# A change to a kernel

A Trainium2 kernel in raw Bass. Each change is traced through the code before it is run; then its result is given, and at the end why.

## The inputs

From the reference program:

~~~python
kernel_name = 'mk_adj_ffn_d1_adj_r2_843f15'
~~~

The reference program's inputs, by name, type and shape:

~~~text
x: float32 [128, 128, 384]
adj: float32 [128, 128, 128]
L0_gnn_Wq: float32 [384, 384]
L0_gnn_Wk: float32 [384, 384]
L0_gnn_Wv: float32 [384, 384]
L0_gnn_bv: float32 [384]
L0_gnn_Wo: float32 [384, 384]
L0_gnn_bo: float32 [384]
L0_ffn_Wqk: float32 [384, 768]
L0_ffn_bqk: float32 [768]
L0_ffn_Wv: float32 [3, 384, 128]
L0_ffn_bv: float32 [3, 128]
L0_ffn_conv_w: float32 [128, 1, 3]
L0_ffn_conv_b: float32 [128]
L0_ffn_glob: float32 [4, 128]
L0_ffn_pos_bias: float32 [64, 64]
L0_ffn_Wg1: float32 [384, 32]
L0_ffn_bg1: float32 [32]
L0_ffn_Wg2: float32 [32, 3]
L0_ffn_bg2: float32 [3]
L0_ffn_Wp: float32 [384, 384]
L0_ffn_bp: float32 [384]
~~~

## The kernel

This version passes the check below. Parts that the changes do not touch are left out, as marked.

~~~python
from contextlib import ExitStack
import concourse.bass as bass
from concourse import mybir
P = 128
ALU = mybir.AluOpType
ACT = mybir.ActivationFunctionType
AXX = mybir.AxisListType.X
F32 = mybir.dt.float32
F32R = mybir.dt.float32r
F16 = mybir.dt.float16
I32 = mybir.dt.int32
NB, T, C = 128, 128, 384
GB = 4
NG = NB // GB
KC = C // P
NH, HD = 12, 32
HPC = P // HD
# ... lines 18 to 24 stand in the diff
QK_SHIFT = 2.0 ** -13
EXP_BITS = 0x7F800000
EXP_ONE = 1 << 23
# ... lines 28 to 30 left out
A_SCALE = float(C) ** -0.5
B_SCALE = float(P) ** -0.5
MASKED = 1.0e30
A_RING, B_RING = 5, 3
EVAC = {"hT": "dve", "qk": "act", "v": "dve", "score": "dve", "turn": "act", "mix": "dve", "proj": "dve"}
# ... lines 36 to 74 stand in the diff
    "pe": """
        A.v.0 A.v.1 A.score.0.0 B.hT.0 B.hT.1 A.score.0.1 B.hT.2 A.score.0.2 A.score.1.0 A.v.2 A.v.3 A.score.1.1
        B.qk.0 B.qk.1 B.v.0 A.score.1.2 B.v.1 A.turn.0.0 B.qk.2 A.turn.0.1 A.turn.0.2 B.v.2 A.score.2.0
        A.score.2.1 A.score.2.2 B.qk.3 A.mix.0 A.turn.1.0 A.turn.1.1 B.qk.4 B.qk.5 A.score.3.0 B.v.3 A.score.3.1
        A.turn.1.2 A.proj.0 A.qk.0 A.mix.1 B.score.0 A.turn.2.0 A.qk.1 A.turn.2.1 A.turn.2.2 B.score.1
        A.score.3.2 A.qk.2 A.qk.3 A.proj.1 A.qk.4 A.qk.5 A.mix.2 B.turn.0 B.turn.1 B.score.2 B.mix.0 B.score.3
        B.mix.1 A.turn.3.0 B.proj.0 A.turn.3.1 B.turn.2 B.proj.1 B.mix.2 A.turn.3.2 A.proj.2 B.turn.3 A.mix.3
        B.proj.2 B.mix.3 A.proj.3 B.proj.3
    """,
# ... lines 84 to 109 stand in the diff
    "pe": """
        A.score.0.0@0 A.score.0.1@0 A.score.0.2@0 B.hT.0@1 B.hT.1@1 B.hT.2@1 A.v.0@0 A.v.1@0 A.score.1.0@0
        A.score.1.1@0 B.qk.0@1 B.v.0@1 B.v.1@1 A.turn.0.0@0 B.qk.1@1 A.score.1.2@0 A.v.2@0 A.turn.0.1@0
        A.score.2.0@0 A.turn.0.2@0 A.mix.0@0 B.v.2@1 A.score.2.1@0 B.v.3@1 A.score.2.2@0 B.qk.2@1 B.qk.3@1
        A.turn.1.0@0 B.qk.4@1 A.score.3.0@0 A.turn.1.1@0 A.turn.1.2@0 A.proj.0@0 B.qk.5@1 A.mix.1@0
# ... lines 115 to 145 left out
    "pool": """
        A.norm.0@0 B.res.0@1 B.res.1@1 B.res.2@1 A.res.0@0 A.norm.1@0 A.res.1@0 A.ln1@0 A.res.2@0 A.res.3@0
        A.norm.2@0 B.res.3@1 B.norm.0@1 A.norm.3@0 A.ln2.0@0 A.ln2.1@0 B.norm.1@1 A.ln2.2@0 A.ln2.3@0 B.norm.2@1
        B.norm.3@1 B.norm.0@0 B.norm.1@0 B.res.0@0 B.norm.2@0 B.norm.3@0 B.res.1@0 B.res.2@0 A.adj@0 B.res.3@0
    """,
    "sp": """
# ... lines 152 to 166 stand in the diff
    program = list(first)
    last = [parse(word) for word in LAST_STEPS.get(engine, "").split()]
    for turn in range(2 if first else 0, NG if last else NG + 2):
        for step in order:
            group = turn - (0 if ahead(step) else 1 if step[0] == "A" else 2)
            if 0 <= group < NG:
                program.append((step, group))
    return program + [(step, NG - 1 - back) for step, back in last]
# ... lines 175 to 186 stand in the diff
            return ctx.enter_context(nc.sbuf_tensor(name, shape, dt))
        def sem(name):
            return ctx.enter_context(nc.semaphore(name))
        bank = {s: [ctx.enter_context(nc.psum_tensor(f"{s}_bank{k}", [P, 512], F32)) for k in range(RING[s])]
                for s in "AB"}
# ... lines 192 to 206 left out
        ident = sb("ident", [P, P])
# ... lines 208 to 218 left out
        conv_in = sb("conv_in", [P, 4])
        conv_neg = sb("conv_neg", [P, 4])
# ... lines 221 to 232 stand in the diff
        V = sb("V", [P, GB, C])
        S = [sb(f"S{k}", [P, NH, T]) for k in range(2)]
        raw_score = sb("raw_score", [P, NH, T])
        PT = [sb(f"PT{k}", [P, HPC * T]) for k in range(KC)]
# ... lines 237 to 240 left out
        mv1 = sb("mv1", [P, GB, 2])
        ve1 = sb("ve1", [P, GB])
        smin = [sb(f"smin{k}", [P, NH]) for k in range(2)]
        smax = [sb(f"smax{k}", [P, NH]) for k in range(2)]
# ... lines 245 to 251 left out
        h2 = sb("h2", [P, GB, C])
# ... lines 253 to 274 left out
        products = {s: sem(f"{s.lower()}_products") for s in ("A", "ahead", "B")}
        evacuated = {(s, e): sem(f"{s.lower()}_{e}_evacuated") for s in ("A", "ahead", "B") for e in ("act", "dve")
                     if (s, e) != ("ahead", "act")}
        hi_ready = {s: sem(f"{s.lower()}_hi_ready") for s in ("A", "ahead", "B")}
        consts_loaded = sem("consts_loaded")
        raw_loaded = [sem(f"raw_loaded{n}") for n in range(8)]
        consts_built, consts_zeroed = sem("consts_built"), sem("consts_zeroed")
        maxima, sums, maxima_turned, tops, tops_spread = (sem(n) for n in (
            "maxima", "sums", "maxima_turned", "tops", "tops_spread"))
        bo_loaded = sem("bo_loaded")
        scale_step, wscale_ready, scales_ready = (sem(n) for n in ("scale_step", "wscale_ready", "scales_ready"))
        qs_stacked, ks_stacked = sem("qs_stacked"), sem("ks_stacked")
        w_hi, w_lo, bias_scaled = sem("w_hi"), sem("w_lo"), sem("bias_scaled")
        w_scaled, w_lo_late = sem("w_scaled"), sem("w_lo_late")
        adj_loaded, adj_scaled, stored = sem("adj_loaded"), sem("adj_scaled"), sem("stored")
        x_loaded = [sem(f"x_loaded{k}") for k in range(2)]
        stats1, moments1, vareps1, rstd1_done, h1_ready = (sem(n) for n in (
# ... lines 292 to 300 stand in the diff
        conv_step, exped2, sums_inverted2, row_factor2, normed2 = (sem(n) for n in (
            "conv_step", "exped2", "sums_inverted2", "row_factor2", "normed2"))
        gate_step, gate_exp = sem("gate_step"), sem("gate_exp")
        program = {e: whole_program(e) for e in ORDER_OF_STEPS}
        def counted(step):
            return "ahead" if ahead(step) else step[0]
# ... lines 307 to 318 left out
        def bank_of(step, g):
            return bank[step[0]][ring_place[step, g] % RING[step[0]]]
        def wait_products(eng, step, g):
            eng.wait_ge(products[counted(step)], product_place[step, g])
        def wait_hi(eng, step, g):
            eng.wait_ge(hi_ready[counted(step)], hi_place[step, g])
        def wait_evacuated(eng, step, g):
            e = evac_engine(step)
            eng.wait_ge(evacuated[counted(step), e], evac_place[e][step, g])
# ... lines 328 to 331 left out
        def following(g):
            return g + 1
        def before(g):
            return g - 1
# ... lines 336 to 347 left out
        rows = [(a_bv, bv_row[:]), (a_bo, bo_row[:]), (b_bv, bvg_row[:, 0:C]), (bg1, bvg_row[:, C:VG]),
# ... lines 349 to 351 left out
        def _(sp):
            sp.dma_start(xin[0][:], dram_group(x, 0)).then_inc(x_loaded[0], 16)
            def load_raw(n):
                src, _, stage, width, _ = raw[n]
                sp.dma_start(staged(stage, width), src).then_inc(raw_loaded[n], 16)
            for n in range(2):
                load_raw(n)
            sp.dma_start(rows[1][1], rows[1][0].unsqueeze(0).broadcast_to([P, C])).then_inc(bo_loaded, 16)
            sp.dma_start(xin[1][:], dram_group(x, 1)).then_inc(x_loaded[1], 16)
            load_raw(2)
            sp.dma_start(adj2[:], dram_group(adj, 0)).then_inc(adj_loaded, 16)
            for n in (3, 4, 5, 6):
                load_raw(n)
            for src, dst in rows[:1] + rows[2:5]:
                sp.dma_start(dst, src.unsqueeze(0).broadcast_to([P, dst.shape[1]])).then_inc(consts_loaded, 16)
            def do(step, g, last):
# ... lines 368 to 392 stand in the diff
                        wait_products(sp, ("A", "score", GB - 1, KC - 1), before(g))
                    src, dst, done = ((q_parts, Qs, qs_stacked), (k_parts, Ks, ks_stacked))[b]
                    heads = dst[:].rearrange("p (c j) t -> p c j t", c=KC)
# ... lines 396 to 400 left out
                if (stage, kind) == ("A", "adj") and not last:
                    wait_evacuated(sp, ("A", "score", GB - 1, KC - 1), g)
                    sp.dma_start(adj2[:], dram_group(adj, following(g))).then_inc(adj_loaded, 16)
                if (stage, kind) == ("B", "proj"):
                    wait_evacuated(sp, step, g)
                    sp.dma_start(out[g * GB + b], x1res[:, b, :]).then_inc(stored, 16)
            groups(sp, "sp", do)
            sp.wait_ge(stored, 16 * NB)
        @block.tensor
        def _(pe):
            pe.wait_ge(consts_built, 1)
            def three_pass(dst, left, right, wait_chunk=None):
                pairs = [(0, 0), (0, 1), (1, 0)]
                for c in range(KC):
                    if wait_chunk:
                        wait_chunk(c)
                    for n, (a, b) in enumerate(pairs):
                        mm = nc.tensor.matmul(dst, left(c)[a], right(c)[b], start=(c == 0 and n == 0),
                                              stop=(c == KC - 1 and n == 2))
                return mm
            def tok(b):
                return slice(b * T, (b + 1) * T)
            def do(step, g, last):
                stage, kind, b, c = step
                if stage == "W":
                    if kind == "warm":
                        for _ in range(WARM[b]):
                            nc.tensor.transpose(bank["B"][2][:, 0:P], ident[:], ident[:])
                        return
                    n = scale_part[b].stop - scale_part[b].start
                    if kind == "turn":
# ... lines 432 to 434 left out
                        nc.tensor.transpose(bank["B"][0][0:n, 0:P], wmax[:, scale_part[b]],
                                            ident[:]).then_inc(maxima_turned, 1)
                    else:
                        pe.wait_ge(tops, b + 1)
                        nc.tensor.matmul(bank["B"][1][:, 0:n], top_col[0:n, b:b + 1].broadcast_to([n, P]),
                                         ident[0:n, 0:n], start=True, stop=True).then_inc(tops_spread, 1)
                    return
                if kind not in EVAC:
                    return
# ... lines 444 to 468 stand in the diff
                            pe.wait_ge(w_lo, 3)
# ... lines 470 to 477 stand in the diff
                            pe.wait_ge(stacked, count(g, 16 * STACK * HPC, 16 * STACK * HPC))
                    for j in range(HPC):
                        mm = nc.tensor.matmul(dst[:, tok(j)], Qs[:, c * HPC + j, tok(b)], Ks[:, c * HPC + j, tok(b)],
                                              start=True, stop=True)
                elif kind == "score":
# ... lines 483 to 485 left out
                    for e in range(NE):
                        mm = nc.tensor.matmul(dst[:, tok(e)], q2[:, e, tok(b)], k2[:, e, tok(b)],
                                              start=True, stop=True)
                elif kind == "turn" and A:
                    pe.wait_ge(normed, count(g, GB * KC, b * KC + c + 1))
                    for j in range(HPC):
                        mm = nc.tensor.transpose(dst[:, tok(j)], S[b % 2][:, c * HPC + j, :], ident[:])
                elif kind == "turn":
                    pe.wait_ge(normed2, count(g, GB, b + 1))
                    for e in range(NE):
                        mm = nc.tensor.transpose(dst[:, tok(e)], S2[b % 2][:, e, :], ident[:])
# ... lines 497 to 511 left out
                elif kind == "proj":
# ... lines 513 to 518 left out
                    L = (oT_hi[b % 2], oT_lo[b % 2]) if A else (yT_hi[b % 2], yT_lo[b % 2])
                    W = WO if A else WP
                    mm = three_pass(dst[:, 0:C], lambda c: [t[:, c, :] for t in L], lambda c: [w[:, c, :] for w in W])
# ... lines 522 to 524 left out
        def _(act):
            def split_hi(n):
# ... lines 527 to 529 left out
                nc.scalar.activation(hi[:], staged(stage, width), ACT.Copy,
                                     scale=wscale[:, col:col + 1]).then_inc(w_hi, 1)
# ... lines 532 to 536 left out
            act.dma_start(bqk_col[:], bqk).then_inc(consts_loaded, 16)
            act.dma_start(conv_in[:, 0:3], conv_w).then_inc(consts_loaded, 16)
            act.dma_start(conv_in[:, 3:4], conv_b).then_inc(consts_loaded, 16)
            act.dma_start(wg2_row[:], wg2.unsqueeze(0).broadcast_to([P, NE, GH])).then_inc(consts_loaded, 16)
            act.dma_start(rows[5][1], rows[5][0].unsqueeze(0).broadcast_to([P, NE])).then_inc(consts_loaded, 16)
            act.wait_ge(consts_built, 1)
            nc.scalar.activation(act_warm[:], ident[:, 0:1], ACT.Exp)
            act.dma_start(staged(V2, VG)[:, :, 0:C], wv2).then_inc(raw_loaded[7], 16)
            act.dma_start(staged(V2, VG)[:, :, C:VG], wg1).then_inc(raw_loaded[7], 16)
# ... lines 546 to 552 stand in the diff
                    weight_sum(b)
                elif stage == "W":
                    wait_evacuated(act, ("A", "qk", 2 * KC - 1, 0), g)
                    heads = Ks[:].rearrange("p (c j) t -> p c j t", c=KC)
                    for n in range(STACK):
# ... lines 558 to 574 stand in the diff
                        act.wait_ge((qs_stacked, ks_stacked)[b // KC], count(g, 16 * STACK * HPC, 0))
                    dst = (q_parts, k_parts)[b // KC][0][:, b % KC, :]
                    nc.scalar.activation(dst, src[:, :], ACT.Copy,
                                         scale=-QK_SHIFT if b < KC else QK_SHIFT).then_inc(hi_ready["ahead"], 1)
                elif kind == "qk":
# ... lines 580 to 584 left out
                    if b == 0:
                        nc.scalar.activation(q2raw[:], src[:, :], ACT.Identity, bias=bqk_col[:, 0:1],
                                             scale=hinv[:, 3:4])
                        ins = nc.scalar.activation(q2[:, 0, :], src[:, :], ACT.Identity, bias=conv_b0[:, 0:1],
                                                   scale=conv_mid[:])
                    elif b < KC:
                        ins = nc.scalar.activation(q2[:, b, :], src[:, :], ACT.Identity, bias=bq_neg[:, b:b + 1],
                                                   scale=q2_unit[:])
                    else:
                        ins = nc.scalar.activation(k2[:, b - KC, :], src[:, :], ACT.Identity, bias=bqk_col[:, b:b + 1],
                                                   scale=hinv[:, 4:5])
# ... lines 596 to 611 left out
                elif kind == "turn":
                    wait_products(act, step, g)
                    dst = PT[c][:, :] if A else PT2[b % 2][:, :]
                    nc.scalar.activation(dst, src[:, 0:dst.shape[1]], ACT.Copy).then_inc(evacuated[stage, "act"], 1)
                elif kind == "mix":
                    wait_products(act, step, g)
                    hi = oT_hi[b % 2] if A else yT_hi[b % 2]
# ... lines 619 to 625 left out
        def _(dve):
            def split_lo(n):
                _, (hi, lo), stage, width, col = raw[n]
                dve.wait_ge(w_hi, n + 1)
                nc.vector.scalar_tensor_tensor(out=lo[:], in0=staged(stage, width), scalar=wscale[:, col:col + 1],
                                               in1=hi[:], op0=ALU.mult, op1=ALU.subtract).then_inc(w_lo, 1)
            k_scale = [0]
            def link_scale(ins):
                ins.then_inc(scale_step, 1)
                k_scale[0] += 1
                dve.wait_ge(scale_step, k_scale[0])
            def weight_max(n):
                _, _, stage, width, col = raw[n]
# ... lines 639 to 650 stand in the diff
                nc.vector.tensor_reduce(top_col[0:n, part:part + 1], bank["B"][0][0:n, 0:P], AXX,
                                        ALU.max).then_inc(tops, 1)
            def weight_scales(part):
# ... lines 654 to 656 left out
                link_scale(nc.vector.tensor_scalar(wtop[:, cols], bank["B"][1][:, 0:n], TINY, None, ALU.max))
                link_scale(nc.vector.tensor_scalar(wexp[:, cols], wtop[:, cols].bitcast(I32), EXP_BITS, None,
                                                   ALU.bitwise_and))
                nc.vector.tensor_scalar(wscale[:, cols].bitcast(I32), wexp[:, cols], -1.0,
                                        float((254 + W_TOP) * EXP_ONE), ALU.mult, ALU.add).then_inc(wscale_ready, 1)
                dve.wait_ge(wscale_ready, part + 1)
            def weight_units(part):
# ... lines 664 to 667 left out
                if part == 0:
# ... lines 669 to 671 left out
                    ins = nc.vector.tensor_scalar(adj_unit[:], s_kk[:], -2.0, None, ALU.mult)
                elif part == 1:
                    ins = nc.vector.tensor_scalar(q2_unit[:], hinv[:, 3:4], -B_SCALE, None, ALU.mult)
                else:
                    ins = nc.vector.tensor_tensor(p_unit[:], winv[:, 6:8], v_inv[:], ALU.mult)
                ins.then_inc(scales_ready, 1)
            def layernorm1(g):
# ... lines 679 to 686 stand in the diff
                dve.wait_ge(stats1, count(g, 1, 1))
                for b in range(GB):
                    ins = nc.vector.bn_aggr(mv1[:, b, :], bn1[:, b, :])
                ins.then_inc(moments1, 1)
            layernorm1(0)
            def scaled_biases():
                dve.wait_ge(scales_ready, 2)
                dve.wait_ge(consts_loaded, 16 * (len(rows) + 3))
# ... lines 695 to 697 left out
                nc.vector.scalar_tensor_tensor(out=conv_b0[:], in0=bqk_col[:, 0:1], scalar=conv_neg[:, 1:2],
                                               in1=conv_neg[:, 3:4], op0=ALU.mult, op1=ALU.add).then_inc(bias_scaled, 1)
                nc.vector.tensor_tensor(conv_mid[:], conv_neg[:, 1:2], hinv[:, 3:4], ALU.mult).then_inc(bias_scaled, 1)
            def value_scales():
                dve.wait_ge(consts_loaded, 16 * (len(rows) + 3))
                for layer, row in enumerate((bv_row, bvg_row)):
                    ins = nc.vector.tensor_reduce(bias_top[:, layer:layer + 1], row[:], AXX, ALU.max,
# ... lines 705 to 721 left out
            def gate(part, g):
# ... lines 723 to 734 left out
                if part == 0:
                    wait_evacuated(dve, ("B", "v", GB - 1, 0), g)
                    link(v.tensor_scalar(g_hid[:], V2[:, :, C:VG], 0.0, None, ALU.max))
                    for e in range(NE):
                        ins = v.tensor_tensor(g_prod[:, e], g_hid[:],
# ... lines 740 to 743 left out
                    ins = v.tensor_reduce(lmax[:], over_e(logit), AXX, ALU.max)
# ... lines 745 to 754 left out
                else:
# ... lines 756 to 760 left out
                    link(v.tensor_reduce(wsum[:], over_e(gates), AXX, ALU.add))
                    link(v.reciprocal(winv[:], wsum[:]))
                    link(v.tensor_tensor(g_w[:], gates[:], each_e(winv), ALU.mult))
# ... lines 764 to 778 stand in the diff
                        weight_scales(b)
                    elif kind == "unit":
                        weight_units(b)
                    elif kind == "values":
                        value_scales()
# ... lines 784 to 797 stand in the diff
                    hi, lo = ((q_parts, k_parts)[b // KC][n][:, b % KC, :] for n in range(2))
                    nc.vector.scalar_tensor_tensor(out=lo, in0=src[:, :], scalar=-QK_SHIFT if b < KC else QK_SHIFT,
                                                   in1=hi, op0=ALU.mult, op1=ALU.subtract).then_inc(freed, 1)
                elif kind == "mix":
                    wait_hi(dve, step, g)
                    hi, lo = (oT_hi[b % 2], oT_lo[b % 2]) if A else (yT_hi[b % 2], yT_lo[b % 2])
                    nc.vector.tensor_tensor(lo[:].rearrange("p c t -> p (c t)"), src[:, 0:C],
                                            hi[:].rearrange("p c t -> p (c t)"),
                                            ALU.subtract).then_inc(freed, 1)
# ... lines 807 to 889 left out
        def _(pool):
# ... lines 891 to 899 left out
            def scale_adj(g):
                pool.wait_ge(adj_loaded, count(g, 16, 16))
# ... lines 902 to 920 stand in the diff
                nc.gpsimd.tensor_scalar(staged(stage, width), staged(stage, width), wscale[:, col:col + 1], 1.0,
                                        ALU.mult, ALU.mult).then_inc(w_scaled, 1)
# ... lines 923 to 929 stand in the diff
                A = stage == "A"
                if kind == "lo":
                    split_lo(b)
                elif stage == "W":
                    pool.wait_ge(scales_ready, 1)
                    scale_adj(0)
                elif kind == "res" and A:
                    if not g == 0:
                        wait_evacuated(pool, ("A", "proj", b, 0), before(g))
                    nc.gpsimd.tensor_tensor(xres[:, b, :], xin[g % 2][:, b, :], bo_row[:], ALU.add).then_inc(xres_ready, 1)
                elif kind == "res":
                    wait_evacuated(pool, ("A", "proj", b, 0), g)
# ... lines 942 to 959 left out
                elif kind == "ln2":
# ... lines 961 to 964 left out
                    nc.gpsimd.tensor_scalar(ve2[:, b:b + 1], mv2[:, b, 1:2], EPS, None, ALU.add).then_inc(vareps2, 1)
# ... lines 966 to 969 left out
                    nc.gpsimd.tensor_scalar(h2[:, b, :], x1[:, b, :], nmean2[:, b:b + 1], rstd2[:, b:b + 1],
                                            ALU.add, ALU.mult).then_inc(h2_ready, 1)
# ... lines 972 to 984 stand in the diff
def kernel(**inputs):
    import numpy as np
    import concourse.bacc as bacc
    from concourse.bass_utils import run_bass_kernel_spmd
    def rows(w):
        w = np.asarray(w)
        return np.ascontiguousarray(w.reshape(w.shape[0] // P, P, w.shape[1]).transpose(1, 0, 2))
    def flat(name):
        return np.ascontiguousarray(np.asarray(inputs[name]).reshape(-1))
    a, f = "L0_gnn_", "L0_ffn_"
# ... lines 995 to 1002 stand in the diff
        "wv": rows(np.asarray(inputs[a + "Wv"]).T),
        "wo": rows(np.asarray(inputs[a + "Wo"]).T),
        "a_bv": flat(a + "bv"),
        "a_bo": flat(a + "bo"),
# ... lines 1007 to 1015 left out
        "b_bp": flat(f + "bp"),
        "conv_w": np.ascontiguousarray(np.asarray(inputs[f + "conv_w"]).reshape(P, 3)),
        "conv_b": np.ascontiguousarray(np.asarray(inputs[f + "conv_b"]).reshape(P, 1)),
    }
# ... lines 1020 to 1026 stand in the diff
~~~

## The check

Each version is built for the chip and then run in the instruction-level simulator with its race detector on. The run must end, and the outputs must be finite and agree with the reference within bounds. A version can fail by a data race, a semaphore race, a deadlock, NaN or inf, wrong values, a read of memory that it has not written, or a refusal by the build. The simulator fills memory that was never written with NaN and refuses most reads of bytes that still belong to an earlier tile.

## Change 1, to the kernel above

~~~diff
--- before.py
+++ after.py
@@ -18,7 +18,6 @@
 STACK = 3
 NE = 3
 GH = 32
-H1_POOL = 2
 VG = C + GH
 EPS = 1e-5
 H_SCALE = 2.0 ** 6
@@ -36,39 +35,42 @@
 RING = {"A": A_RING, "B": B_RING}
 FIRST_STEPS = {
     "pe": """
-        A.hT.0@0 W.turn.0@0 W.spread.0@0 A.hT.1@0 A.hT.2@0 W.warm.1@0 A.qk.0@0 A.qk.1@0 W.turn.1@0 A.qk.2@0
-        A.qk.3@0 W.spread.1@0 A.qk.4@0 A.qk.5@0 W.turn.2@0 A.v.0@0 W.spread.2@0 W.warm.0@0 A.score.0.0@0
-        A.score.0.1@0 A.score.0.2@0 A.v.1@0 A.v.2@0 A.score.1.0@0 A.score.1.1@0 A.v.3@0 A.hT.0@1 A.score.1.2@0
-        A.turn.0.0@0 A.turn.0.1@0 A.score.2.0@0 A.hT.1@1 A.hT.2@1 A.turn.0.2@0 A.score.2.1@0 A.score.2.2@0
-        A.qk.0@1 A.mix.0@0 A.turn.1.0@0 A.qk.1@1 A.turn.1.1@0 A.score.3.0@0 A.score.3.1@0 A.turn.1.2@0 A.qk.2@1
-        A.score.3.2@0 A.qk.3@1 A.mix.1@0 A.turn.2.0@0 A.qk.4@1 A.turn.2.1@0 A.qk.5@1 A.turn.2.2@0 A.proj.0@0
-        A.proj.1@0 A.mix.2@0 A.turn.3.0@0 A.turn.3.1@0 A.turn.3.2@0 A.proj.2@0 A.mix.3@0 A.proj.3@0
+        W.turn.0@0 W.spread.0@0 W.warm.1@0 A.qk.0@0 A.qk.1@0 W.turn.1@0 A.qk.2@0 A.qk.3@0 W.spread.1@0 A.qk.4@0
+        A.qk.5@0 W.turn.2@0 A.v.0@0 W.spread.2@0 W.warm.0@0 A.score.0.0@0 A.score.0.1@0 A.score.0.2@0 A.v.1@0
+        A.v.2@0 A.score.1.0@0 A.score.1.1@0 A.v.3@0 A.score.1.2@0 A.turn.0.0@0 A.turn.0.1@0 A.score.2.0@0
+        A.turn.0.2@0 A.score.2.1@0 A.score.2.2@0 A.qk.0@1 A.mix.0@0 A.turn.1.0@0 A.qk.1@1 A.turn.1.1@0
+        A.score.3.0@0 A.score.3.1@0 A.turn.1.2@0 A.qk.2@1 A.score.3.2@0 A.qk.3@1 A.mix.1@0 A.turn.2.0@0 A.qk.4@1
+        A.turn.2.1@0 A.qk.5@1 A.turn.2.2@0 A.proj.0@0 A.proj.1@0 A.mix.2@0 A.turn.3.0@0 A.turn.3.1@0
+        A.turn.3.2@0 A.proj.2@0 A.mix.3@0 A.proj.3@0
     """,
     "act": """
-        A.hT.0@0 W.hi.0@0 A.hT.1@0 W.hi.1@0 A.hT.2@0 W.sum.5@0 W.sum.4@0 A.qk.0@0 A.qk.1@0 W.sum.3@0 A.qk.2@0
-        A.qk.3@0 W.sum.6@0 A.qk.4@0 A.qk.5@0 W.hi.2@0 W.stack.1@0 A.score.0.0@0 A.score.0.1@0 A.score.0.2@0
-        W.hi.3@0 A.hT.0@1 A.score.1.0@0 W.hi.4@0 A.score.1.1@0 A.score.1.2@0 A.hT.1@1 A.turn.0.0@0 W.hi.5@0
-        A.turn.0.1@0 A.hT.2@1 A.score.2.0@0 A.turn.0.2@0 W.hi.6@0 A.score.2.1@0 A.mix.0@0 A.qk.0@1 A.turn.1.0@0
-        A.qk.1@1 A.turn.1.1@0 W.hi.7@0 A.turn.1.2@0 A.score.2.2@0 A.qk.2@1 A.score.3.0@0 A.score.3.1@0 A.mix.1@0
-        A.qk.3@1 A.turn.2.0@0 A.qk.4@1 A.score.3.2@0 A.turn.2.1@0 A.turn.2.2@0 A.qk.5@1 A.mix.2@0 A.turn.3.0@0
-        A.turn.3.1@0 A.turn.3.2@0 A.mix.3@0
+        A.hT.0@0 W.hi.0@0 A.hT.1@0 W.hi.1@0 A.hT.2@0 A.hT.3@0 W.sum.5@0 W.sum.4@0 A.qk.0@0 A.qk.1@0 W.sum.3@0
+        A.qk.2@0 A.qk.3@0 W.sum.6@0 A.qk.4@0 A.qk.5@0 W.hi.2@0 W.stack.1@0 A.score.0.0@0 A.score.0.1@0
+        A.score.0.2@0 W.hi.3@0 A.hT.0@1 A.score.1.0@0 W.hi.4@0 A.score.1.1@0 A.score.1.2@0 A.hT.1@1 A.turn.0.0@0
+        W.hi.5@0 A.turn.0.1@0 A.hT.2@1 A.hT.3@1 A.score.2.0@0 A.turn.0.2@0 W.hi.6@0 A.score.2.1@0 A.mix.0@0
+        A.qk.0@1 A.turn.1.0@0 A.qk.1@1 A.turn.1.1@0 W.hi.7@0 A.turn.1.2@0 A.score.2.2@0 A.qk.2@1 A.score.3.0@0
+        A.score.3.1@0 A.mix.1@0 A.qk.3@1 A.turn.2.0@0 A.qk.4@1 A.score.3.2@0 A.turn.2.1@0 A.turn.2.2@0 A.qk.5@1
+        A.mix.2@0 A.turn.3.0@0 A.turn.3.1@0 A.turn.3.2@0 A.mix.3@0
     """,
     "dve": """
-        W.max.0@0 W.share.0@0 W.max.1@0 W.top.0@0 W.scale.0@0 W.max.2@0 W.lo.0@0 A.hT.0@0 A.hT.1@0 A.hT.2@0
-        W.max.7@0 W.unit.0@0 A.qk.0@0 W.lo.1@0 A.qk.1@0 A.qk.2@0 W.top.1@0 W.scale.1@0 W.unit.1@0 A.qk.3@0
-        A.qk.4@0 A.qk.5@0 A.ln1@0 W.lo.2@0 W.top.2@0 W.values.0@0 W.scale.2@0 A.score.0.0@0 A.v.0@0
+        W.max.0@0 W.max.1@0 W.top.0@0 W.scale.0@0 W.max.2@0 W.lo.0@0 A.hT.0@0 A.hT.1@0 A.hT.2@0
+        A.hT.3@0 W.max.7@0 W.unit.0@0 A.qk.0@0 W.lo.1@0 A.qk.1@0 A.qk.2@0 W.top.1@0 W.scale.1@0 W.unit.1@0
+        A.qk.3@0 A.qk.4@0 A.qk.5@0 A.ln1@0 W.lo.2@0 W.top.2@0 W.values.0@0 W.scale.2@0 A.score.0.0@0 A.v.0@0
         A.score.0.1@0 A.v.1@0 A.score.0.2@0 A.v.2@0 A.smax.0@0 A.score.1.0@0 A.norm.0@0 A.hT.0@1 A.score.1.1@0
-        A.score.1.2@0 A.v.3@0 W.bias.0@0 A.smax.1@0 A.norm.1@0 A.hT.1@1 A.score.2.0@0 A.hT.2@1 A.score.2.1@0
-        A.score.2.2@0 W.lo.3@0 W.unit.2@0 A.mix.0@0 A.qk.0@1 A.qk.1@1 A.smax.2@0 A.score.3.0@0 A.norm.2@0
-        A.score.3.1@0 A.qk.2@1 A.score.3.2@0 A.qk.3@1 A.mix.1@0 A.qk.4@1 A.smax.3@0 A.norm.3@0 A.proj.0@0
-        A.qk.5@1 A.proj.1@0 A.ln2.0@0 A.mix.2@0 A.ln2.1@0 A.proj.2@0 A.ln2.2@0 A.mix.3@0 A.proj.3@0 A.ln2.3@0
+        A.score.1.2@0 A.v.3@0 W.bias.0@0 A.smax.1@0 A.norm.1@0 A.hT.1@1 A.score.2.0@0 A.hT.2@1 A.hT.3@1
+        A.score.2.1@0 A.score.2.2@0 W.lo.3@0 W.unit.2@0 A.mix.0@0 A.qk.0@1 A.qk.1@1 A.smax.2@0 A.score.3.0@0
+        A.norm.2@0 A.score.3.1@0 A.qk.2@1 A.score.3.2@0 A.qk.3@1 A.mix.1@0 A.qk.4@1 A.smax.3@0 A.norm.3@0
+        A.proj.0@0 A.qk.5@1 A.proj.1@0 A.ln2.0@0 A.mix.2@0 A.ln2.1@0 A.proj.2@0 A.ln2.2@0 A.mix.3@0 A.proj.3@0
+        A.ln2.3@0
     """,
     "pool": """
-        A.res.0@0 A.ln1@0 A.h1@1 W.adj.0@0 A.res.1@0 A.res.2@0 A.norm.0@0 A.res.3@0 W.lo.4@0 A.norm.1@0 W.lo.5@0
-        W.lo.6@0 A.norm.2@0 W.lo.7@0 A.norm.3@0 A.adj@0 A.ln2.0@0 A.ln2.1@0 A.ln2.2@0 A.ln2.3@0
+        A.res.0@0 A.ln1@0 A.h1.0@1 A.h1.1@1 W.adj.0@0 A.res.1@0 A.res.2@0 A.norm.0@0 A.h1.2@1 A.res.3@0 W.lo.4@0
+        A.norm.1@0 A.h1.3@1 W.lo.5@0 W.lo.6@0 A.norm.2@0 W.lo.7@0 A.norm.3@0 A.adj@0 A.ln2.0@0 A.ln2.1@0
+        A.ln2.2@0 A.ln2.3@0
     """,
     "sp": """
-        A.stack.0@0 A.stack.1@0 A.adj@0 A.res@0 A.stack.0@1 A.stack.1@1 A.xT@1
+        A.hT.0@0 A.hT.1@0 A.hT.2@0 A.hT.3@0 A.stack.0@0 A.stack.1@0 A.adj@0 A.res@0 A.hT.0@1 A.hT.1@1 A.hT.2@1
+        A.hT.3@1 A.stack.0@1 A.stack.1@1
     """,
 }
 ORDER_OF_STEPS = {
@@ -84,26 +86,27 @@
     "act": """
         B.hT.0 B.hT.1 A.score.0.0 B.hT.2 A.score.0.1 A.score.0.2 B.qk.0 B.qk.1 A.score.1.0 A.score.1.1
         A.score.1.2 A.turn.0.0 A.turn.0.1 A.turn.0.2 B.qk.2 A.score.2.0 B.qk.3 A.turn.1.0 A.hT.0 A.mix.0 A.hT.1
-        A.turn.1.1 A.hT.2 B.qk.4 A.score.2.1 B.qk.5 A.score.2.2 A.turn.1.2 A.qk.0 A.mix.1 A.score.3.0 A.qk.1
-        A.turn.2.0 A.turn.2.1 A.turn.2.2 A.score.3.1 B.gate.0 A.score.3.2 B.score.0 A.qk.2 B.gate.1 B.score.1
-        B.turn.0 A.mix.2 B.turn.1 A.qk.3 B.mix.0 B.score.2 A.qk.4 B.mix.1 A.qk.5 B.turn.2 B.score.3 A.turn.3.0
-        A.turn.3.1 B.mix.2 A.turn.3.2 A.mix.3 B.turn.3 B.mix.3
+        A.turn.1.1 A.hT.2 A.hT.3 B.qk.4 A.score.2.1 B.qk.5 A.score.2.2 A.turn.1.2 A.qk.0 A.mix.1 A.score.3.0
+        A.qk.1 A.turn.2.0 A.turn.2.1 A.turn.2.2 A.score.3.1 B.gate.0 A.score.3.2 B.score.0 A.qk.2 B.gate.1
+        B.score.1 B.turn.0 A.mix.2 B.turn.1 A.qk.3 B.mix.0 B.score.2 A.qk.4 B.mix.1 A.qk.5 B.turn.2 B.score.3
+        A.turn.3.0 A.turn.3.1 B.mix.2 A.turn.3.2 A.mix.3 B.turn.3 B.mix.3
     """,
     "dve": """
         A.ln1 A.v.0 A.v.1 A.score.0.0 A.score.0.1 B.hT.0 B.hT.1 A.score.0.2 B.hT.2 A.smax.0 A.norm.0 A.v.2 A.v.3
         A.score.1.0 A.score.1.1 A.score.1.2 B.v.0 A.smax.1 B.v.1 A.norm.1 B.conv A.score.2.0 A.score.2.1
-        A.score.2.2 A.hm.0 B.v.2 A.hm.1 A.hm.2 A.hT.0 A.mix.0 A.smax.2 A.hT.1 A.hT.2 B.v.3 A.score.3.0 A.proj.0
-        A.norm.2 A.score.3.1 A.qk.0 A.mix.1 B.gate.0 B.score.0 A.qk.1 A.score.3.2 B.gate.1 B.score.1 B.gate.2
-        B.norm.0 A.qk.2 B.norm.1 A.smax.3 A.norm.3 B.score.2 A.qk.3 B.mix.0 A.proj.1 B.norm.2 B.score.3 B.mix.1
-        B.proj.0 A.qk.4 A.mix.2 A.qk.5 B.norm.3 B.proj.1 A.ln2.0 B.mix.2 A.ln2.1 A.proj.2 A.mix.3 A.ln2.2
-        B.mix.3 B.proj.2 A.proj.3 A.ln2.3 B.proj.3
+        A.score.2.2 B.v.2 A.hT.0 A.mix.0 A.smax.2 A.hT.1 A.hT.2 A.hT.3 B.v.3 A.score.3.0 A.proj.0 A.norm.2
+        A.score.3.1 A.qk.0 A.mix.1 B.gate.0 B.score.0 A.qk.1 A.score.3.2 B.gate.1 B.score.1 B.gate.2 B.norm.0
+        A.qk.2 B.norm.1 A.smax.3 A.norm.3 B.score.2 A.qk.3 B.mix.0 A.proj.1 B.norm.2 B.score.3 B.mix.1 B.proj.0
+        A.qk.4 A.mix.2 A.qk.5 B.norm.3 B.proj.1 A.ln2.0 B.mix.2 A.ln2.1 A.proj.2 A.mix.3 A.ln2.2 B.mix.3
+        B.proj.2 A.proj.3 A.ln2.3 B.proj.3
     """,
     "pool": """
-        A.res.0 A.ln1 A.res.1 B.res.0 B.res.1 A.norm.0 A.res.2 A.res.3 A.norm.1 A.hx.0 A.hx.1 A.hx.2 A.norm.2
-        B.norm.0 B.norm.1 B.res.2 A.norm.3 B.norm.2 B.norm.3 A.ln2.0 B.res.3 A.ln2.1 A.ln2.2 A.ln2.3 A.adj
+        A.res.0 A.ln1 A.res.1 B.res.0 B.res.1 A.norm.0 A.res.2 A.res.3 A.norm.1 A.h1.0 A.h1.1 A.h1.2 A.h1.3
+        A.norm.2 B.norm.0 B.norm.1 B.res.2 A.norm.3 B.norm.2 B.norm.3 A.ln2.0 B.res.3 A.ln2.1 A.ln2.2 A.ln2.3
+        A.adj
     """,
     "sp": """
-        A.stat A.rows A.xT A.stack.0 A.res A.adj A.stack.1 B.proj.0 B.proj.1 B.proj.2 B.proj.3
+        A.hT.0 A.hT.1 A.hT.2 A.hT.3 A.stack.0 A.res A.adj A.stack.1 B.proj.0 B.proj.1 B.proj.2 B.proj.3
     """,
 }
 LAST_STEPS = {
@@ -152,15 +155,15 @@
         B.proj.0@1 B.proj.1@1 A.res@0 B.proj.2@1 B.proj.3@1 B.proj.0@0 A.adj@0 B.proj.1@0 B.proj.2@0 B.proj.3@0
     """,
 }
-def turned(step, g):
-    return step[:2] == ("A", "hT") and g >= TURNED
+def crossed(step):
+    return step[:2] == ("A", "hT")
 def parse(word):
     word, _, group = word.partition("@")
     stage, kind, *at = word.split(".")
     step = (stage, kind, *([int(n) for n in at] + [0, 0])[:2])
     return (step, int(group)) if group else step
 def ahead(step):
-    return step[0] == "A" and step[1] in ("hT", "qk", "stack", "xT", "stat", "rows", "hx", "hm")
+    return step[0] == "A" and step[1] in ("hT", "qk", "stack", "h1")
 def whole_program(engine):
     first = [parse(word) for word in FIRST_STEPS.get(engine, "").split()]
     order = [parse(word) for word in ORDER_OF_STEPS[engine].split()]
@@ -175,12 +178,11 @@
 GATE_LINKS = 17
 WARM = (24, 12)
 LATE = 4
-TURNED = 2
 def evac_engine(step):
     return "dve" if step[:2] == ("A", "qk") else EVAC.get(step[1])
 def count(group, per_group, k):
     return group * per_group + k
-def build(nc, x, xT, stat_rows, adj, wq, wk, wv, wo, a_bv, a_bo, wqk, bqk, wv2, wg1, wp, b_bv, bg1, wg2, bg2, b_bp,
+def build(nc, x, adj, wq, wk, wv, wo, a_bv, a_bo, wqk, bqk, wv2, wg1, wp, b_bv, bg1, wg2, bg2, b_bp,
           conv_w, conv_b, out):
     with ExitStack() as ctx:
         def sb(name, shape, dt=F32):
@@ -221,12 +223,11 @@
         conv_b0 = sb("conv_b0", [P, 1])
         xin = [sb(f"xin{k}", [P, GB, C]) for k in range(2)]
         xres = sb("xres", [P, GB, C])
-        xt = sb("xt", [P, KC, GB * T])
-        h1 = xt[:].rearrange("p c n -> p (c n)").rearrange("p (b n) -> p b n", b=GB)
+        h1 = sb("h1", [P, 2, C])
+        h1_parts = sb("h1_parts", [P, GB, 2, C], F16)
+        h1T = sb("h1T", [P, GB, 2 * KC, T], F16)
         stat = [sb(f"stat{k}", [P, 2, GB]) for k in range(2)]
-        stat_wide = sb("stat_wide", [P, 2, GB * T])
-        hT_hi = {s: sb(f"{s.lower()}_hT_hi", [P, KC, GB * T], F16) for s in "AB"}
-        hT_lo = {s: sb(f"{s.lower()}_hT_lo", [P, KC, GB * T], F16) for s in "AB"}
+        hT_hi, hT_lo = (sb(f"b_hT_{p}", [P, KC, GB * T], F16) for p in ("hi", "lo"))
         q_parts, k_parts = ([sb(f"{n}_{p}", [P, KC, GB * T], F16) for p in ("hi", "lo")] for n in "qk")
         Qs = sb("Qs", [STACK * HD, NH, GB * T], F16)
         Ks = sb("Ks", [STACK * HD, NH, GB * T], F16)
@@ -292,9 +293,7 @@
             "stats1", "moments1", "vareps1", "rstd1_done", "h1_ready"))
         stats2, moments2, vareps2, rstd2_done, h2_ready = (sem(n) for n in (
             "stats2", "moments2", "vareps2", "rstd2_done", "h2_ready"))
-        h1_share_ready = sem("h1_share_ready")
-        xT_loaded, stat_stored, stat_spread = sem("xT_loaded"), sem("stat_stored"), sem("stat_spread")
-        centred, hx_ready = sem("centred"), sem("hx_ready")
+        h1_turned = sem("h1_turned")
         xres_ready, x1res_ready = sem("xres_ready"), sem("x1res_ready")
         maxed, exped, guard, row_factor, normed = (sem(n) for n in (
             "maxed", "exped", "guard", "row_factor", "normed"))
@@ -368,25 +367,15 @@
                 stage, kind, b, _ = step
                 if (stage, kind) == ("A", "res") and g + 2 < NG:
                     sp.wait_ge(xres_ready, count(g, GB, GB))
-                    if g == 0:
-                        sp.wait_ge(h1_share_ready, 1)
+                    sp.wait_ge(h1_ready, count(g, GB, GB))
                     sp.dma_start(xin[g % 2][:], dram_group(x, g + 2)).then_inc(x_loaded[g % 2], 16)
-                if (stage, kind) == ("A", "xT") and not last:
-                    if following(g) == TURNED:
-                        wait_products(sp, ("A", "hT", KC - 1, 0), g)
-                    else:
-                        wait_evacuated(sp, ("A", "hT", KC - 1, 0), g)
-                    sp.dma_start(xt[:], xT[following(g)]).then_inc(xT_loaded, 16)
-                if (stage, kind) == ("A", "stat"):
-                    sp.wait_ge(rstd1_done, count(g, 1, 1))
-                    sp.dma_start(stat_rows[g].rearrange("q b t -> t q b"), stat[g % 2][:],
-                                 allow_slow_non_contiguous=True).then_inc(stat_stored, 16)
-                if (stage, kind) == ("A", "rows"):
-                    sp.wait_ge(stat_stored, count(g - TURNED, 16, 16))
-                    if g > TURNED:
-                        sp.wait_ge(hx_ready, count(g - TURNED, KC, 0))
-                    sp.dma_start(stat_wide[:], stat_rows[g].rearrange("q b t -> q (b t)").unsqueeze(0)
-                                 .broadcast_to([P, 2, GB * T])).then_inc(stat_spread, 16)
+                if (stage, kind) == ("A", "hT"):
+                    wait_evacuated(sp, step, g)
+                    if b == 0 and not g == 0:
+                        wait_products(sp, ("A", "v", GB - 1, 0), before(g))
+                        wait_products(sp, ("A", "qk", 2 * KC - 1, 0), before(g))
+                    sp.dma_start_transpose(h1T[:, b, :, :],
+                                           h1_parts[:, b, :, :].rearrange("p n c -> p (n c)")).then_inc(h1_turned, 16)
                 if (stage, kind) == ("A", "stack"):
                     wait_evacuated(sp, ("A", "qk", (b + 1) * KC - 1, 0), g)
                     if not g == 0:
@@ -444,25 +433,25 @@
                 A = stage == "A"
                 wait_bank(pe, step, g)
                 dst = bank_of(step, g)
-                wait_hT = (lambda c: wait_evacuated(pe, (stage, "hT", c, 0), g)) if b == 0 else None
+                wait_hT = (lambda c: wait_evacuated(pe, ("B", "hT", c, 0), g)) if b == 0 and not A else None
+                if A and kind == "qk" and b == 0:
+                    pe.wait_ge(h1_turned, count(g, 16 * GB, 16 * GB))
+                def columns(c):
+                    return [h1T[:, :, n + c, :] for n in (0, KC)] if A else [h[:, c, :] for h in (hT_hi, hT_lo)]
+                def tokens(c):
+                    return [h1T[:, b, n + c, :] for n in (0, KC)] if A else [h[:, c, tok(b)] for h in (hT_hi, hT_lo)]
                 if kind == "hT":
                     if b == 0:
-                        if A:
-                            pe.wait_ge(h1_ready, count(g, 1, 1))
-                            if g == 0:
-                                pe.wait_ge(h1_share_ready, 1)
-                        else:
-                            pe.wait_ge(h2_ready, count(g, GB, GB))
-                    h = h1 if A else h2
+                        pe.wait_ge(h2_ready, count(g, GB, GB))
                     for n in range(GB):
-                        mm = nc.tensor.transpose(dst[:, tok(n)], h[:, n, b * P:(b + 1) * P], ident[:])
+                        mm = nc.tensor.transpose(dst[:, tok(n)], h2[:, n, b * P:(b + 1) * P], ident[:])
                 elif kind == "qk":
                     if g == 0 and b % KC == 0:
                         pe.wait_ge(w_lo if A else w_lo_late, 1 + b // KC)
                     W = ((WQ, WK) if A else (WQ2, WK2))[b // KC]
                     m = b % KC
                     mm = three_pass(dst[:, :], lambda c: [w[:, c, m * P:(m + 1) * P] for w in W],
-                                    lambda c: [h[stage][:, c, :] for h in (hT_hi, hT_lo)], wait_hT)
+                                    columns, wait_hT)
                 elif kind == "v":
                     if g == 0 and b == 0:
                         if A:
@@ -470,8 +459,7 @@
                         else:
                             pe.wait_ge(w_lo_late, 4)
                     W, n = (WV, C) if A else (WV2, VG)
-                    mm = three_pass(dst[:, 0:n], lambda c: [h[stage][:, c, tok(b)] for h in (hT_hi, hT_lo)],
-                                    lambda c: [w[:, c, :] for w in W], wait_hT)
+                    mm = three_pass(dst[:, 0:n], tokens, lambda c: [w[:, c, :] for w in W], wait_hT)
                 elif kind == "score" and A:
                     if b == 0 and c == 0:
                         for stacked in (qs_stacked, ks_stacked):
@@ -546,7 +534,7 @@
             def do(step, g, last):
                 stage, kind, b, c = step
                 A = stage == "A"
-                src = bank_of(step, g) if kind in EVAC and not turned(step, g) else None
+                src = bank_of(step, g) if kind in EVAC and not crossed(step) else None
                 if kind == "hi":
                     split_hi(b)
                 elif kind == "sum":
@@ -558,17 +546,16 @@
                         for j in range(HPC // 2, HPC):
                             act.dma_start(heads[n * HD:(n + 1) * HD, :, j, :],
                                           k_parts[n % 2][j * HD:(j + 1) * HD, :, :]).then_inc(ks_stacked, 16)
-                elif kind == "hT" and A and g >= TURNED:
-                    act.wait_ge(hx_ready, count(g - TURNED, KC, b + 1))
-                    if b == 0:
-                        wait_products(act, ("A", "v", GB - 1, 0), before(g))
-                        wait_products(act, ("A", "qk", 2 * KC - 1, 0), before(g))
-                    nc.scalar.activation(hT_hi["A"][:, b, :], xt[:, b, :], ACT.Copy, scale=H_SCALE)\
+                elif kind == "hT" and A:
+                    act.wait_ge(h1_ready, count(g, GB, b + 1))
+                    if b == 0 and not g == 0:
+                        act.wait_ge(h1_turned, count(g, 16 * GB, 0))
+                    nc.scalar.activation(h1_parts[:, b, 0, :], h1[:, b % 2, :], ACT.Copy, scale=H_SCALE)\
                         .then_inc(hi_ready["ahead"], 1)
                 elif kind == "hT":
                     wait_products(act, step, g)
-                    nc.scalar.activation(hT_hi[stage][:, b, :], src[:, :], ACT.Copy, scale=H_SCALE)\
-                        .then_inc(hi_ready[counted(step)], 1)
+                    nc.scalar.activation(hT_hi[:, b, :], src[:, :], ACT.Copy, scale=H_SCALE)\
+                        .then_inc(hi_ready["B"], 1)
                 elif kind == "qk" and A:
                     wait_products(act, step, g)
                     if not g == 0:
@@ -639,12 +626,6 @@
                 dve.wait_ge(raw_loaded[n], 32 if n == 7 else 16)
                 nc.vector.tensor_reduce(wmax[:, col:col + 1], staged(stage, width), mybir.AxisListType.XY,
                                         ALU.max, apply_absolute_value=True).then_inc(maxima, 1)
-            def h_share():
-                dve.wait_ge(rstd1_done, 1)
-                for b in range(H1_POOL, GB):
-                    ins = nc.vector.tensor_scalar(h1[:, b, :], xin[0][:, b, :], mv1[:, b, 0:1], stat[0][:, 1, b:b + 1],
-                                                  ALU.subtract, ALU.mult)
-                ins.then_inc(h1_share_ready, 1)
             def weight_tops(part):
                 n = scale_part[part].stop - scale_part[part].start
                 dve.wait_ge(maxima_turned, part + 1)
@@ -679,8 +660,6 @@
                 dve.wait_ge(x_loaded[g % 2], count(g // 2, 16, 16))
                 if g > 0:
                     dve.wait_ge(vareps1, count(g, 1, 0))
-                if g == 1:
-                    dve.wait_ge(h1_share_ready, 1)
                 for b in range(GB):
                     ins = nc.vector.bn_stats(bn1[:, b, :], xin[g % 2][:, b, :])
                 ins.then_inc(stats1, 1)
@@ -764,15 +743,13 @@
             def do(step, g, last):
                 stage, kind, b, c = step
                 A = stage == "A"
-                src = bank_of(step, g) if kind in EVAC and not turned(step, g) else None
+                src = bank_of(step, g) if kind in EVAC and not crossed(step) else None
                 freed = evacuated[counted(step), "dve"] if stage != "W" else None
                 if kind == "lo":
                     split_lo(b)
                 elif stage == "W":
                     if kind == "max":
                         weight_max(b)
-                    elif kind == "share":
-                        h_share()
                     elif kind == "top":
                         weight_tops(b)
                     elif kind == "scale":
@@ -784,14 +761,12 @@
                     else:
                         scaled_biases()
                         consts_done()
-                elif kind == "hm":
-                    dve.wait_ge(centred, count(g - TURNED, KC, b + 1))
-                    nc.vector.tensor_tensor(xt[:, b, :], xt[:, b, :], stat_wide[:, 1, :], ALU.mult).then_inc(hx_ready, 1)
                 elif kind == "hT":
                     wait_hi(dve, step, g)
-                    rows_T = xt[:, b, :] if turned(step, g) else src[:, :]
-                    nc.vector.scalar_tensor_tensor(out=hT_lo[stage][:, b, :], in0=rows_T, scalar=H_SCALE,
-                                                   in1=hT_hi[stage][:, b, :], op0=ALU.mult, op1=ALU.subtract)\
+                    rows_in, hi, lo = ((h1[:, b % 2, :], h1_parts[:, b, 0, :], h1_parts[:, b, 1, :]) if A else
+                                       (src[:, :], hT_hi[:, b, :], hT_lo[:, b, :]))
+                    nc.vector.scalar_tensor_tensor(out=lo, in0=rows_in, scalar=H_SCALE, in1=hi,
+                                                   op0=ALU.mult, op1=ALU.subtract)\
                         .then_inc(freed, 1)
                 elif kind == "qk":
                     wait_hi(dve, step, g)
@@ -902,19 +877,19 @@
                 nc.gpsimd.tensor_scalar(adj2[:], adj2[:], adj_unit[:], 1.0, ALU.mult, ALU.mult).then_inc(adj_scaled, 1)
             def statistics1(g):
                 pool.wait_ge(moments1, count(g, 1, 1))
-                if g >= TURNED + 2:
-                    pool.wait_ge(stat_stored, count(g - TURNED, 16, -16))
                 nmean1, rstd1 = stat[g % 2][:, 0, :], stat[g % 2][:, 1, :]
                 nc.gpsimd.tensor_scalar(nmean1, mv1[:, :, 0], -1.0, None, ALU.mult)
                 nc.gpsimd.tensor_scalar(ve1[:], mv1[:, :, 1], EPS, None, ALU.add).then_inc(vareps1, 1)
                 pool.wait_ge(vareps1, count(g, 1, 1))
                 nc.gpsimd.tensor_tensor(rstd1, ve1[:], half[:], ALU.pow).then_inc(rstd1_done, 1)
-            def normed_rows1(g):
+            def normed_rows1(g, b):
                 pool.wait_ge(rstd1_done, count(g, 1, 1))
-                for b in range(H1_POOL if g == 0 else GB):
-                    ins = nc.gpsimd.tensor_scalar(h1[:, b, :], xin[g % 2][:, b, :], stat[g % 2][:, 0, b:b + 1],
-                                                  stat[g % 2][:, 1, b:b + 1], ALU.add, ALU.mult)
-                ins.then_inc(h1_ready, 1)
+                if b >= 2:
+                    wait_evacuated(pool, ("A", "hT", b - 2, 0), g)
+                elif not g == 0:
+                    wait_evacuated(pool, ("A", "hT", b + 2, 0), before(g))
+                nc.gpsimd.tensor_scalar(h1[:, b % 2, :], xin[g % 2][:, b, :], stat[g % 2][:, 0, b:b + 1],
+                                        stat[g % 2][:, 1, b:b + 1], ALU.add, ALU.mult).then_inc(h1_ready, 1)
             def split_lo(n):
                 _, (hi, lo), stage, width, col = raw[n]
                 pool.wait_ge(w_hi, n + 1)
@@ -923,7 +898,8 @@
                 pool.wait_ge(w_scaled, n + 1 - LATE)
                 nc.gpsimd.tensor_tensor(lo[:], staged(stage, width), hi[:], ALU.subtract).then_inc(w_lo_late, 1)
             statistics1(0)
-            normed_rows1(0)
+            for b in range(GB):
+                normed_rows1(0, b)
             pool.wait_ge(bo_loaded, 16)
             def do(step, g, last):
                 stage, kind, b, c = step
@@ -972,13 +948,7 @@
                 elif kind == "ln1" and not last:
                     statistics1(following(g))
                 elif kind == "h1":
-                    wait_products(pool, ("A", "hT", KC - 1, 0), before(g))
-                    normed_rows1(g)
-                elif kind == "hx":
-                    if b == 0:
-                        pool.wait_ge(xT_loaded, count(g - TURNED, 16, 16))
-                        pool.wait_ge(stat_spread, count(g - TURNED, 16, 16))
-                    nc.gpsimd.tensor_tensor(xt[:, b, :], xt[:, b, :], stat_wide[:, 0, :], ALU.add).then_inc(centred, 1)
+                    normed_rows1(g, b)
                 elif kind == "adj" and not last:
                     scale_adj(following(g))
             groups(pool, "pool", do)
@@ -995,8 +965,6 @@
     wv2 = np.asarray(inputs[f + "Wv"]).transpose(1, 0, 2).reshape(C, C)
     arrays = {
         "x": np.ascontiguousarray(inputs["x"]),
-        "xT": np.ascontiguousarray(np.asarray(inputs["x"]).reshape(NG, GB, T, KC, P).transpose(0, 4, 3, 1, 2)
-                                   .reshape(NG, P, KC, GB * T)),
         "adj": np.ascontiguousarray(inputs["adj"]),
         "wq": rows(np.asarray(inputs[a + "Wq"]).T),
         "wk": rows(np.asarray(inputs[a + "Wk"]).T),
@@ -1020,7 +988,6 @@
     nc = bacc.Bacc("TRN2", target_bir_lowering=False, num_devices=1)
     aps = {n: nc.dram_tensor(f"in_{n}", v.shape, F32, kind="ExternalInput").ap() for n, v in arrays.items()}
     out = nc.dram_tensor("out", (NB, T, C), F32, kind="ExternalOutput").ap()
-    stat_rows = nc.dram_tensor("stat_rows", (NG, 2, GB, T), F32, kind="Internal").ap()
-    build(nc, out=out, stat_rows=stat_rows, **aps)
+    build(nc, out=out, **aps)
     r = run_bass_kernel_spmd(nc, [{f"in_{n}": v for n, v in arrays.items()}], core_ids=[0])
     return r.results[0]["out"]
~~~

### Trace

1. Hunks in order.
   - `H1_POOL` goes.
   - `FIRST_STEPS`: pe loses `A.hT`; act and dve gain `A.hT.3`; pool splits `A.h1@1` in four; sp gains `A.hT.0..3` for groups 0 and 1.
   - `ORDER_OF_STEPS`: `hm`, `hx`, `stat`, `rows`, `xT` go; `A.hT.3`, `A.h1.0..3` and sp `A.hT.*` come.
   - `turned` becomes `crossed`; `ahead` now names `h1`.
   - `build` loses `xT` and `stat_rows`.
   - Buffers: `xt`, `stat_wide` and A's `hT_hi/lo` go; `h1` [P,2,C], `h1_parts` and `h1T` (fp16) come.
   - Semaphores: `h1_turned` replaces six.
   - SP: `res` waits `h1_ready`; new transposing DMA.
   - PE: waits on `h1_turned`; new `columns`/`tokens`.
   - Act and DVE `hT`: row-major split into `h1_parts`.
   - DVE: `h_share` and its waits go.
   - Pool: per-b `normed_rows1`.
   - Host: `xT`, `stat_rows` go.

2. Space. Removed bytes per partition: `xt` 6144, `stat_wide` 4096, A's hT pair 2*3072 = 6144, in all 16384. Added: `h1` 3072, `h1_parts` 6144, `h1T` 6144, in all 15360. The total shrinks by 1024, so it closes.

3. Is the transpose operand legal? It is issued from SP (HWDGE), SBUF destination, fp16, 128 partitions; the source row is 2*384 = 768 columns, giving six 128-blocks, which `h1T[:, b, :, :]` = [P,6,128] holds. This fits the Trainium skill's DMA page: HWDGE only, 2-byte dtype, partitions a multiple of 16. Block n holds hi chunks 0..2 and lo chunks 3..5, and `for n in (0, KC)` with `n + c` picks them so. All transposes come from SP, one stream. This closes.

4. `h1` slots. Pool writes slot `b % 2`. For b=2 it waits for DVE's `A.hT.0` of the same group; for b=0 with g>0, for `A.hT.2` of group g-1. DVE waited with `wait_hi` on act, so both readers are done. Act reads after `h1_ready` reaches 4g+b+1. For g=0, b=0 and 1 run freely, and b=2 waits DVE `A.hT.0@0`.

5. Can that prologue wait block? DVE reaches `A.hT.0@0` after `W.max.0 W.max.1 W.top.0 W.scale.0 W.max.2 W.lo.0`. `W.lo.0` needs act `W.hi.0`, which follows `A.hT.0@0`, satisfied by `h1_ready` = 1. PE begins with `W.turn.0 W.spread.0`, no longer behind a transpose. No printed line returns to the pool, so it proceeds to b=3 and `h1_ready` = 4.

6. `h1_parts` and `h1_turned`. Act at b=0 of g>0 waits 64g, so group g-1's four transposes have all landed before the overwrite. PE waits 64(g+1): 64 for g=0, 128 for g=1. Group g's transposes cannot start before act passed 64g, and group g+1's need PE's `A.v.3` and `A.qk.5` of g, so no later increment meets an earlier wait. The shared semaphore is always awaited at the full sum of the batch, which heeds the DMA page's warning about two DMAs on one semaphore.

7. `h1T` overwrite: SP at b=0 of g>0 waits products of `A.v.3` and `A.qk.5` of g-1. In `FIRST_STEPS` pe, `A.v.3@0` stands before `A.qk.0@1`, so that wait alone can be met.

8. `xin` refill: SP `res` waits `xres_ready` 4(g+1) and `h1_ready` 4(g+1); both pool readers are done, and the DVE statistics came before them. Closes. `mv1` is now read only by pool's statistics, and layernorm1(1) waits `vareps1` 1.

9. SP order in the first steps: `A.hT.0@0 A.hT.1@0 A.hT.2@0 A.hT.3@0 A.stack.0@0 A.stack.1@0 A.adj@0 A.res@0 A.hT.0@1 ...`. Question: can the steps before `A.hT.0@1` be passed? Group 0's `hT` waits DVE evacuations, fine. The stacks wait DVE `A.qk.2@0` and `A.qk.5@0`, fed by PE after `h1_turned` 64, fine.

10. Next is `A.adj@0`. With g=0 and not last, it runs `wait_evacuated(sp, ("A", "score", GB - 1, KC - 1), g)`, the DVE evacuation of `A.score.3.2@0`. Where is that produced? PE's first list reads `A.score.2.2@0 A.qk.0@1 A.mix.0@0 A.turn.1.0@0 A.qk.1@1 A.turn.1.1@0 A.score.3.0@0 ... A.qk.2@1 A.score.3.2@0`. So `A.qk.0@1` stands before `A.score.3.2@0` on PE.

11. What does `A.qk.0@1` wait for? `if A and kind == "qk" and b == 0: pe.wait_ge(h1_turned, count(g, 16 * GB, 16 * GB))` is 128 for g=1. Group 0's transposes bring it only to 64. The other 64 come from SP's `A.hT.0..3@1`, which stand behind `A.adj@0` in SP's own program.

12. The cycle: SP waits at `A.adj@0` for DVE `A.score.3.2@0`; DVE needs PE's product of that score; PE is stopped at `A.qk.0@1` waiting for 128; only SP's later steps can raise it. DVE alone gives the same: its list has `A.qk.0@1 A.qk.1@1 A.smax.2@0 A.score.3.0@0 ... A.score.3.2@0`, with `A.qk.0@1` waiting on act, and act on PE.

13. Could another path break it? `h1_turned` is incremented by one line only, the SP transpose. `evacuated["A","dve"]` might reach the count by other A steps, but its place for `A.score.3.2@0` counts DVE steps in order, and DVE cannot pass `A.qk.0@1`. Lines 307 to 318, which build the places, are left out, but the name and use of `evac_place[e][step, g]` leave no earlier meaning. Nor is the step skipped: group 0 is not the last group.

14. Did the old order have this? There PE itself made group 1's hT from `h1`, waiting on pool, and `A.adj@0` before `A.xT@1` gated only group 2. The new dependence of PE on SP makes the position of `A.adj@0` matter.

15. Steady turns: sp has `A.hT.0..3`, `A.stack.0`, `A.res`, `A.adj`, so hT of group t precedes the adj of t-1, and its wait on `A.v.3` of t-1 is early in PE's list. No cycle is seen among those lines. Act's `A.hT.3` needs pool `h1.3`, hence DVE `A.hT.1`, which follows `A.smax.2`; the body of `smax` is left out, so that place is not decided.

16. Weighing: slots, bytes, counts and operand shapes close; the wait cycle of steps 10 to 13 holds on every schedule, since all three queues are in program order and no timing enters. The forecast is that the kernel stops in the first steps, with SP at `A.adj@0` and PE at `A.qk.0@1`.

Verdict before the run: it deadlocks (chance of passing: 4 in 100).

### Result

The version deadlocked.

~~~text
DeadlockException: Deadlock detected!
simulate(): machine quiescent with 37 timeline(s) still parked — deadlock:
  core 0 I-1901: parked on SemWait { wait: SyncWait { sync_type: semaphore, id: 153, ant_name: Some("h1_turned"), wait_mode: sem_ge_imm, wait_value: Some(128), wait_reg: None }, receive_overhead_ns: 29 }
  core 0 I-20258: parked on SemWait { wait: SyncWait { sync_type: semaphore, id: 100, ant_name: Some("a_products"), wait_mode: sem_ge_imm, wait_value: Some(17), wait_reg: None }, receive_overhead_ns: 8 }
  core 0 I-25977: parked on SemWait { wait: SyncWait { sync_type: semaphore, id: 108, ant_name: Some("a_hi_ready"), wait_mode: sem_ge_imm, wait_value: Some(1), wait_reg: None }, receive_overhead_ns: 7 }
[cut]
~~~

## Trying a fix

Step 12 found it. I-1901 waits `h1_turned` 128 at PE's `A.qk.0@1`. Recounting PE's list, `a_products` 17 is `A.mix.0@0`, directly behind, and `a_hi_ready` 1 is its high half. Group 1's transposes must precede SP's `A.adj@0`; the steady list already does this.

~~~diff
--- before.py
+++ after.py
@@ -70,6 +70,6 @@
     """,
     "sp": """
-        A.hT.0@0 A.hT.1@0 A.hT.2@0 A.hT.3@0 A.stack.0@0 A.stack.1@0 A.adj@0 A.res@0 A.hT.0@1 A.hT.1@1 A.hT.2@1
-        A.hT.3@1 A.stack.0@1 A.stack.1@1
+        A.hT.0@0 A.hT.1@0 A.hT.2@0 A.hT.3@0 A.stack.0@0 A.stack.1@0 A.res@0 A.hT.0@1 A.hT.1@1 A.hT.2@1
+        A.hT.3@1 A.adj@0 A.stack.0@1 A.stack.1@1
     """,
 }
~~~

SP can now raise `h1_turned` to 128 after `A.res@0`, which needs only pool's `A.res.3@0` and `h1_ready` 4. PE then passes `A.qk.0@1` and later produces `A.score.3.2@0` for `A.adj@0`. No count or byte changes. The remaining risk is a hidden fault in the steady turns, where `A.hT.3` needs DVE `A.hT.1` behind `A.smax.2`, whose body is left out. A pass is more likely than not. Chance of passing: 72 in 100.

The patched version passed the check.

The run confirms the reordered `sp` list; the patched version was not run on a chip. The patch cures the fault and drops no wait: `A.score.3.2@0` already stands behind `A.qk.0@1` on PE, and that step needs group 1's transposes, so `A.adj@0` cannot pass its wait before they have landed. The forecast's risk around `A.smax.2` did not show. Assigning 17 and 1 to `A.mix.0@0` rests on left-out counting lines, a guess the cause does not mark. No other printed place needs mending.

## Why change 1 failed

The deciding rule comes from the code: each engine runs its list in order, and no other printed line raises `h1_turned`. The Trainium skill's page on hangs names unsatisfiable semaphore waits as a cause, so a chip would hang too (not run). In the passing kernel `A.adj@0` stood early as well, but PE made group 1's `hT` itself after `h1_ready` from Pool, needing nothing from SP behind that step.

The trace in hindsight. The forecast was right. Steps 10 to 12 decided it. Step 14 is too narrow in one point: in the old SP list `A.adj@0` also stood before `A.stack.0@1` and `A.stack.1@1`, so it did not gate only group 2; the forecast does not rest on this. The recounts hold: 16384 bytes removed against 15360 added, six semaphores removed, 64 per group.

Step 12 follows DVE through `A.qk.0@1`; DVE likely stops one entry earlier, at `A.mix.0@0`, which leaves the cycle intact. Step 13 guessed at the left-out lines that build the wait places, and said so; the parked product wait fits that reading. Step 15 left the `smax` body undecided; the patched version passes with the same steady lists, so no deadlock arises there in the simulator.

To carry over. When work moves from one engine to another's in-order list, such as a transpose from PE to SP, check every earlier wait in the new list for something that needs, directly or through other engines, a step the consumer reaches only after it has the moved result.
